# A change to a kernel

A Trainium2 kernel in raw Bass. Each change is traced through the code before it is run; then its result is given, and at the end why.

## The inputs

From the reference program:

~~~python
kernel_name = 'mk_flamingo_gated_d2_seqx_r4_47b527'
~~~

The reference program's inputs, by name, type and shape:

~~~text
x: float32 [16, 128, 512]
ctx_2048: float32 [16, 128, 512]
mask_BxS2_bk0: bool [16, 128]
g_xattn: float32 [2]
g_ffn: float32 [2]
L0_xattn_norm_w: float32 [512]
L0_xattn_wq: float32 [512, 512]
L0_xattn_wk: float32 [512, 512]
L0_xattn_wv: float32 [512, 512]
L0_xattn_wo: float32 [512, 512]
L0_xattn_wg: float32 [512, 512]
L0_ffn_weight: float32 [512, 512]
L0_ffn_bias: float32 [512]
L1_ffn_gate_w: float32 [16, 512]
L1_ffn_expert_bias: float32 [16]
L1_ffn_w1: float32 [16, 512, 352]
L1_ffn_w2: float32 [16, 352, 512]
L1_ffn_w3: float32 [16, 512, 352]
L1_ffn_sw1: float32 [512, 704]
L1_ffn_sw2: float32 [704, 512]
L1_ffn_sw3: float32 [512, 704]
~~~

## The kernel

This version passes the check below. Parts that the changes do not touch are left out, as marked.

~~~python
from contextlib import ExitStack
import concourse.bass as bass
from concourse import mybir
ALU = mybir.AluOpType
ACT = mybir.ActivationFunctionType
AX = mybir.AxisListType
F32 = mybir.dt.float32
F32R = mybir.dt.float32r
BF16 = mybir.dt.bfloat16
U8 = mybir.dt.uint8
U32 = mybir.dt.uint32
I32 = mybir.dt.int32
P = 128
NB, S, D = 16, 128, 512
KC = D // P
GB = 4
NG = NB // GB
GT = GB * S
NH, HD = 16, 32
HQ = P // HD
SCALE0 = float(HD) ** -0.5
# ... lines 22 to 24 left out
E, I, TOPK = 16, 352, 4
# ... lines 26 to 29 left out
NSH = 2
UT = 4
TRIPS = NT // UT
SCALE_STEPS = 11
IC = [P, P, I - 2 * P]
RAW = 2 * KC * I + 3 * D
# ... lines 36 to 42 stand in the diff
    return pe.matmul(out, lhs(1), rhs(0), start=False, stop=last)
def program(nc, x, ctx_in, mask, g_x, g_f, norm_w, wq, wk, wv, wo, wg, fw, fb,
            gate_w, ebias, w1, w2, w3, sw1, sw2, sw3, out):
    with ExitStack() as top:
        def sb(name, shape, dt=F32):
            return top.enter_context(nc.sbuf_tensor(name, shape, dt))
        X = sb("X", [P, NB, D])
# ... lines 50 to 54 left out
        identF = sb("identF", [P, P])
        identB = sb("identB", [P, P], BF16)
        onesF = sb("onesF", [P, P])
        onesB = sb("onesB", [P, P], BF16)
        tg = sb("tg", [P, 4])
        parts = dict(X=X, bst=bst, mean=mean, rstd=rstd, tmp16=tmp16, identF=identF, identB=identB, onesF=onesF,
                     onesB=onesB, nhalf=nhalf, tg=tg)
        parts["rows_d"] = nc.dram_tensor("rows_d", [T_ALL + PADS, D], F32, kind="Internal").ap()
        parts["row_out"] = [top.enter_context(nc.semaphore(f"row_out{b}")) for b in range(GB)]
        for n in ("sw13_in", "sw2_in"):
            parts[n] = top.enter_context(nc.semaphore(n))
        for e in ("pool", "sp", "dve", "act"):
            parts[f"passed_{e}"] = top.enter_context(nc.semaphore(f"passed_{e}"))
# ... lines 68 to 92 left out
def attention_and_ternary(nc, c, x, g_x, g_f, fw, fb, ctx_in, mask, norm_w, wq, wk, wv, wo, wg, sw1, sw2, sw3):
    X, identF = c["X"], c["identF"]
    with ExitStack() as st:
        def sb(name, shape, dt=F32):
            return st.enter_context(nc.sbuf_tensor(name, shape, dt))
        def sem(name):
            return st.enter_context(nc.semaphore(name))
        def bank(name, n):
            return [st.enter_context(nc.psum_tensor(f"{name}{i}", [P, 512], F32)) for i in range(n)]
        W = {n: sb(f"W{n}", [P, 2, KC, D], F32R) for n in "kqv"}
        with ExitStack() as shortly:
            xt0 = shortly.enter_context(nc.sbuf_tensor("columns_first", [P, XT_PAD + 2 * KC * GT], F32R))[:, XT_PAD:]
        XT0 = c["XT0"] = xt0.rearrange("p (h k t) -> p h k t", h=2, k=KC)
        W.update({n: sb(f"W{n}", [P, 2, KC, D], F32R) for n in "go"})
# ... lines 107 to 118 stand in the diff
        kT = sb("kT", [P, 2, KC, 2 * S])
        with ExitStack() as shortly:
# ... lines 121 to 131 stand in the diff
        wT = sb("fwT", [P, KC, D], BF16)
        grow = sb("fgrow", [P, D])
        brow = sb("fbrow", [P, D])
        u = sb("fu", [P, D])
        uT = sb("fuT", [P, D], BF16)
        dg = sb("fdg", [P, P])
        sc = sb("fsc", [P, 2, 4])
        sm = sb("fsm", [P, 4, KC])
# ... lines 140 to 142 left out
        ak, aq = (flat(W["k"][:, :, :, :])[:, n * 4 * D:(n + 1) * 4 * D].rearrange("p (b h d) -> p b h d", b=2, h=2) for n in range(2))
        avT = flat(W["v"][:, :, :, :])[:, 0:4 * D].rearrange("p (b h d) -> p b h d", b=2, h=2)
        as_ = flat(W["q"][:, :, :, :]).rearrange("p (m h d) -> p m h d", m=KC, h=2)
        asg = flat(kT[:, :, :, :]).rearrange("p (m d) -> p m d", m=KC)
        aCX = [CT[:, n, :] for n in range(2)] + [qT[:, 0, :, :].rearrange("p k t -> p (k t)")[:, n * D:(n + 1) * D] for n in range(2)]
# ... lines 148 to 155 stand in the diff
                   v=[X[:, 3 * GB + o_, :] for o_ in range(KC)], g=[t[:, 1, :, :].rearrange("p k t -> p (k t)")[:, h * D:(h + 1) * D] for t in (qT, kT) for h in range(2)],
                   o=[flat_(t)[:, h * D:(h + 1) * D] for t in (pr, pT) for h in range(2)])
        dram = dict(k=wk, q=wq, v=wv, g=wg, o=wo)
# ... lines 159 to 166 stand in the diff
                if word in ("sw", "gt", "mf"):
                    out.append((word, 0))
                    continue
                kind, *nums = word.split(".")
                nums = [int(n) if n.lstrip("-").isdigit() else n for n in nums]
                if kind in TILED:
                    nums[0] += GB * g
                    if not 0 <= nums[0] < NB:
                        continue
                elif kind in ("q", "k"):
# ... lines 177 to 186 stand in the diff
                        continue
                elif kind in ("ra", "rb", "rd"):
                    nums[0] += 2 * g
                    if not 0 <= nums[0] < NB // 2:
                        continue
                    nums[0] += FIRST
                elif kind in ("xa", "xb", "xd"):
                    kind = "r" + kind[1]
                out.append((kind, *nums))
# ... lines 196 to 202 stand in the diff
        plan = steps(start, 0)
        for g in range(NG):
            d = during.get(g, ("",) * 10)
# ... lines 206 to 229 stand in the diff
                   44: "ta.2", 48: "tb.2", 50: "tc.2", 52: "ta.3", 54: "rn.0", 56: "tb.3 rn.1", 58: "tc.3", 60: "rT.0",
                   62: "rT.1"}
        MS = NB * KC
        for m in range(MS):
            b, n = m // KC, m % KC
# ... lines 235 to 244 left out
            if n == 1 and b + 2 < NB:
                text += [f"qh.{b + 2} ks.{b + 2}"]
            if n == KC - 1 and b + GB < NB:
                text += [f"cx.{b + GB}"]
            plan += steps(" ".join(text), NG)
# ... lines 250 to 263 stand in the diff
        def up_to(kinds, sub, n):
            return len([s for s in list(order[kinds])[:max(n, 0)] if s[0] in sub])
        def wait(eng, sem_, n):
            if n > 0:
                eng.wait_ge(sem_, n)
        w_in = {n: sem(f"w_in_{n}") for n in ORDER}
        g_in, nw_in, mask_in, mg_in, b_in, c_in, f_in = (sem(n) for n in (
            "g_in", "nw_in", "mask_in", "mg_in", "b_in", "c_in", "f_in"))
        x_in = [sem(f"x_in{q}") for q in range(NG)]
        zeroed, consts, gates_bc, tg_ready, hg_ready, b_ready = (sem(n) for n in (
            "zeroed", "consts", "gates_bc", "tg_ready", "hg_ready", "b_ready"))
        m_ready, m_tr, m_col = sem("m_ready"), sem("m_tr"), sem("m_col")
# ... lines 276 to 292 stand in the diff
                eng.wait_ge(m_fill, at(M_KINDS, ("aO", b)))
            else:
                eng.wait_ge(as_used, (KC - 1) * b + n + 1)
        def projected(eng, n, t):
            eng.wait_ge(m_fill, at(M_KINDS, (n, t, KC - 1) if n in "qk" else (n, t)))
        with nc.Block() as block:
            @block.sync
            def _(sp):
# ... lines 301 to 308 left out
                def load_masks(g):
                    sp.dma_start(mask_g[:, :, :], mask[g * GB:(g + 1) * GB].rearrange("(a b) m -> a b m", a=1)
                                 .to_broadcast([P, GB, S])).then_inc(mg_in, 16)
# ... lines 312 to 364 left out
            def _(pool):
# ... lines 366 to 378 left out
                def power(i, second):
                    t, nh = c["tmp16"][:, :, scaled[i]], c["nhalf"][:, scaled[i]]
                    src, dst = (6, 5) if second else (4, 3)
                    pool.wait_ge(scales, SCALE_STEPS * i + (10 if second else 7))
                    pool.tensor_tensor(t[:, dst, :], t[:, src, :], nh, ALU.pow).then_inc(powered, 1)
                for s in plan:
# ... lines 385 to 409 left out
                    elif kind == "oP":
                        pool.wait_ge(m_dve, at(BY_DVE, s))
                        pool.tensor_tensor(X[:, t, :], X[:, t, :], upd[:, :], ALU.add).then_inc(added, 1)
                    elif kind == "uT":
                        pool.wait_ge(q_step, U_STEPS * t + 1)
                        pool.wait_ge(b_ready, 1)
                        pool.tensor_tensor(X[:, t, :], X[:, t, :], brow[:, :], ALU.add).then_inc(biased, 1)
                    elif kind == "fm":
                        pool.wait_ge(m_dve, at(BY_DVE, s))
                        pool.wait_ge(biased, t + 1)
                        pool.tensor_tensor(X[:, t, :], X[:, t, :], upd[:, :], ALU.add).then_inc(added, 1)
            @block.tensor
            def _(pe):
                def weight(n):
                    pe.wait_ge(w_in[n], 16 * KC)
                    for kc in range(KC):
                        f = KC * ORDER.index(n) + kc
                        wait(pe, w_hi, f - len(RING) + 1)
                        wait(pe, w_lo, f - len(RING) + 1)
# ... lines 429 to 431 left out
                        i.then_inc(w_tr, 1)
                def transposes(s, tf):
                    kind, t, bk = s[0], s[1], T[(tf - 1) % 2]
                    if kind == "ft":
# ... lines 436 to 441 stand in the diff
                        for k in range(KC):
                            i = pe.transpose(bk[:, k * P:(k + 1) * P], src(k), identF[:, :])
                    i.then_inc(t_fill, 1)
                def project(s, mf):
                    kind, t, bk = s[0], s[1], M[(mf - 1) % 2]
                    if kind in ("q", "k"):
                        a = xT if kind == "q" else cT
                        for k in range(KC):
                            i = mm3(pe, bk[:, 0:2 * S], lambda h: W[kind][:, h, k, s[2] * P:(s[2] + 1) * P],
                                    lambda h: a[:, t % 2, h, k, :], k == 0, k == KC - 1)
# ... lines 452 to 457 stand in the diff
                        w = W["o" if kind == "oP" else kind]
                        cols = slice(t % 2 * S, t % 2 * S + S)
                        for k in range(KC):
                            lhs = {"v": lambda h: cT[:, t // 2 % 2, h, k, cols], "g": lambda h: xT[:, t // 2 % 2, h, k, cols],
                                   "oP": lambda h: oT[:, h, k, :]}[kind]
                            i = mm3(pe, bk[:, :], lhs, lambda h: w[:, h, k, :], k == 0, k == KC - 1)
                    i.then_inc(m_fill, 1)
                pe.wait_ge(consts, 3)
                for s in plan:
# ... lines 467 to 469 left out
                    elif kind == "gt":
                        pe.wait_ge(g_in, 32)
                        pe.matmul(M[0][:, 0:4], c["onesF"][0:1, :], gates[0:1, :], start=True, stop=True).then_inc(gates_bc, 1)
                        pe.wait_ge(m_ready, 1)
                        pe.transpose(M[1][:, 0:NB], mask_f, identF[0:NB, 0:NB]).then_inc(m_tr, 1)
                    elif kind in T_KINDS:
                        tf = at(T_KINDS, s)
                        wait(pe, t_hi, tf - 2)
                        wait(pe, t_lo, up_to(T_KINDS, SPLIT, tf - 2))
# ... lines 479 to 481 left out
                            pe.wait_ge(row_ready, t + 1)
                        elif kind == "aT":
                            pe.wait_ge(ac_in[t % GB], 16 * (t // GB + 1))
                        elif kind == "cT":
# ... lines 486 to 491 stand in the diff
                            pe.wait_ge(consts, 5)
                            pe.wait_ge(f_step, F_STEPS * t + 7)
                        transposes(s, tf)
                    elif kind == "aS":
# ... lines 496 to 507 stand in the diff
                            True, True).then_inc(as_fill, 1)
                    elif kind in ("ap", "aO"):
                        n = s[2] if kind == "ap" else KC - 1
                        m, mf = KC * t + n, at(M_KINDS, ("aO", t))
                        if n == 0:
                            wait(pe, m_act, up_to(M_KINDS, BY_ACT, mf - 2))
                            wait(pe, m_dve, up_to(M_KINDS, BY_DVE, mf - 2))
                            pe.wait_ge(t_lo, at(SPLIT, ("aT", t)))
# ... lines 516 to 518 left out
                        i.then_inc(as_used if kind == "ap" else m_fill, 1)
                    elif kind in M_KINDS:
                        mf = at(M_KINDS, s)
                        wait(pe, m_act, up_to(M_KINDS, BY_ACT, mf - 2))
                        wait(pe, m_dve, up_to(M_KINDS, BY_DVE, mf - 2))
# ... lines 524 to 527 left out
                        if kind in ("q", "k"):
                            n = ORDER.index(kind)
                            pe.wait_ge(w_lo, KC * (n + 1))
                            pe.wait_ge(t_lo, at(SPLIT, ("xT" if kind == "q" else "cT", 2 * t + 1)))
                        elif kind == "v":
                            pe.wait_ge(w_lo, KC * (ORDER.index("v") + 1))
                            pe.wait_ge(t_lo, at(SPLIT, ("cT", t)))
                        elif kind == "g":
                            pe.wait_ge(w_lo, KC * (ORDER.index("g") + 1))
                            pe.wait_ge(t_lo, at(SPLIT, ("xT", t)))
# ... lines 538 to 596 stand in the diff
                    kind, t = s[0], s[1]
                    if kind == "gt":
                        act.wait_ge(gates_bc, 1)
                        act.activation(c["tg"][:, :], M[0][:, 0:4], ACT.Tanh).then_inc(tg_ready, 1)
                    elif kind == "Wh":
# ... lines 602 to 605 left out
                        for kc in s[2:] or range(KC):
                            f = KC * ORDER.index(t) + kc
                            act.wait_ge(w_tr, f + 1)
                            act.activation(W[t][:, 0, kc, :], RING[f % len(RING)][:, :], ACT.Copy, scale=scale_of(t, kc))\
                                .then_inc(w_hi, 1)
                    elif kind in T_KINDS:
                        tf = at(T_KINDS, s)
                        src = T[(tf - 1) % 2][:, :]
                        act.wait_ge(t_fill, tf)
                        if kind == "aT":
# ... lines 616 to 619 left out
                            act.activation(avT[:, t % 2, 0, :], src, ACT.Copy).then_inc(t_hi, 1)
                        elif kind == "rT":
                            projected(act, "g", NB - 1)
                            projected(act, "oP", NB - 1)
                            act.activation(XT0[:, 0, :, t * P:(t + 1) * P], src.rearrange("p (k n) -> p k n", k=KC), ACT.Copy)\
                                .then_inc(t_hi, 1)
                        elif kind in SPLIT:
                            wait(act, m_fill, max(at(M_KINDS, (n, b)) for n in "gv" for b in (t // 2 * 2 - 4, t // 2 * 2 - 3)))
# ... lines 628 to 636 stand in the diff
                                act.wait_ge(t_fill, at(T_KINDS, ("ft", KC - 1)))
                            act.activation(uT[:, :], src, ACT.Copy, bias=-ROUND).then_inc(t_hi, 1)
                        else:
                            act.activation(wT[:, :, t * P:(t + 1) * P],
                                           src.bitcast(BF16)[:, 0:D].rearrange("p (k n) -> p k n", k=KC), ACT.Copy)\
                                .then_inc(t_hi, 1)
                    elif kind in BY_ACT:
                        mf = at(M_KINDS, s)
# ... lines 645 to 652 stand in the diff
                        else:
                            wait(act, s_out, 8 * (2 * t - 2))
                            act.activation((qT if kind == "q" else kT)[:, t % 2, s[2], :], src[:, 0:2 * S], ACT.Copy)\
                                .then_inc(m_act, 1)
                    elif kind == "rn":
# ... lines 658 to 664 stand in the diff
                        act.wait_ge(a_shift, 1 if t < fresh[0].stop else 2)
                        if t < 2:
                            act.wait_ge(t_fill, at(T_KINDS, ("xT", NB - 2 + t)))
                        else:
# ... lines 669 to 671 left out
                    elif kind == "qh":
# ... lines 673 to 677 left out
                        act.activation(aq[:, t % 2, 0, :], axn[:, t % 2, :], ACT.Copy).then_inc(aq_hi, 1)
                    elif kind == "ag":
# ... lines 680 to 682 left out
                        act.activation(asg[:, n, :], RING[n][:, :], ACT.Sigmoid, scale=SCALE1)
                        if t:
                            summed(act, m - KC)
                        act.activation(as_[:, n, 0, :], RING[n][:, :], ACT.Sigmoid, scale=SCALE1).then_inc(as_hi, 1)
# ... lines 687 to 706 stand in the diff
            def _(dve):
                def scale_step(i, n, *instrs):
                    for instr in instrs:
                        instr.then_inc(scales, 1)
# ... lines 711 to 780 left out
                for s in plan:
# ... lines 782 to 813 left out
                    elif kind == "aO":
                        mf = at(M_KINDS, s)
# ... lines 816 to 831 left out
                    elif kind in SPLIT:
                        tf = at(T_KINDS, s)
                        dve.wait_ge(t_hi, tf)
# ... lines 835 to 838 left out
                    elif kind in STATS:
                        if kind == "sx":
                            dve.wait_ge(x_in[t // GB], 16)
                        else:
                            dve.wait_ge(added, at(X_UPD, ("oP" if kind == "st" else "fm", t)))
                        dve.bn_stats(c["bst"][:, t, :], X[:, t, :]).then_inc(seen, 1)
# ... lines 845 to 850 left out
                    elif kind == "rd":
                        scale_d(t)
                    elif kind == "nm":
                        wait(dve, t_fill, at(T_KINDS, ("xT", t - 2)))
# ... lines 855 to 868 stand in the diff
                        mf = at(M_KINDS, s)
# ... lines 870 to 876 stand in the diff
                        dve.wait_ge(m_fill, mf)
                        dve.wait_ge(m_act, at(BY_ACT, ("fg", KC - 1)))
                        wait(dve, added, at(X_UPD, s) - 1)
                        dve.scalar_tensor_tensor(out=upd[:, :], in0=M[(mf - 1) % 2][:, :], scalar=sc[:, t % 2, 1:2],
                                                 in1=grow[:, :], op0=ALU.mult, op1=ALU.mult).then_inc(m_dve, 1)
                    elif kind == "u":
                        quantise(t)
# ... lines 884 to 890 stand in the diff
                        wait(dve, p_exp, t - 1)
# ... lines 892 to 905 stand in the diff
                        dve.tensor_tensor(lo_, o[:, :], hi_.bitcast(F32), ALU.subtract).then_inc(o_lo, 1)
def experts(nc, c, gate_w, ebias, w1, w2, w3, sw1, sw2, sw3, out):
    rows_d = c["rows_d"]
    with ExitStack() as st:
        def sb(name, shape, dt=F32):
            return st.enter_context(nc.sbuf_tensor(name, shape, dt))
        m = dict(meta=sb("m_meta", [1, META], I32),
                 pos=sb("m_pos", [P, NB, 8]), vals=sb("m_vals", [P, NB, TOPK, 3]), rows_d=rows_d, out_rows=out.rearrange("b p d -> (b p) d"),
                 stored=st.enter_context(nc.semaphore("stored")),
                 first=sb("m_first", [P, 2, D]), g_in=[st.enter_context(nc.semaphore(f"g_in{b}")) for b in range(UT)],
                 rowid=sb("m_rowid", [P, NT + UT], U32), wgt=sb("m_wgt", [P, NT + 3]),
                 W13=sb("m_W13", [P, 2, KC, 2, I], F32R), W2=sb("m_W2", [P, 2, 3, D], F32R))
        with ExitStack() as shortly:
            m["raw"] = shortly.enter_context(nc.sbuf_tensor("m_raw", [P, 2, RAW], F32))
# ... lines 920 to 942 left out
def routing_and_shared_expert(nc, c, m, gate_w, ebias, w1, w2, w3, sw1, sw2, sw3):
    X = c["X"]
    with ExitStack() as st:
        def sb(name, shape, dt=F32):
            return st.enter_context(nc.sbuf_tensor(name, shape, dt))
        def sem(name):
            return st.enter_context(nc.semaphore(name))
        def bank(name, n):
            return [st.enter_context(nc.psum_tensor(f"{name}{i}", [P, 512], F32)) for i in range(n)]
# ... lines 952 to 959 left out
        A, B, Y = bank("eA", 2), bank("eB", 2), bank("eY", 2)
        T = Y
# ... lines 962 to 1017 left out
        cols = spare_cols[:, 5 * E:6 * E]
# ... lines 1019 to 1027 left out
        w13_in, w2_in, w_hi, w_lo = sem("ew13_in"), sem("ew2_in"), sem("ew_hi"), sem("ew_lo")
# ... lines 1029 to 1032 left out
        NU = NSH * NG
# ... lines 1034 to 1041 left out
        def part(b, n):
            q1, q3, q2 = (r1, r3, r2) if b else c["shared_raw"]
            raw, dst, pp, ks = ((q1, W1[b], P, slice(0, KC)), (q3, W3[b], P, slice(0, KC)), (q2, W2[b], P, slice(0, 2)),
                                (q2, W2[b], IC[2], slice(2, 3)))[n]
            return raw[0:pp, ks, :], dst[0:pp, 0, ks, :], dst[0:pp, 1, ks, :]
        def wait(eng, s_, n):
            if n > 0:
                eng.wait_ge(s_, n)
        with nc.Block() as block:
            @block.sync
            def _(sp):
                def load_second():
                    b = 1
                    cols = slice(b * I, (b + 1) * I)
# ... lines 1056 to 1134 left out
            def _(pe):
# ... lines 1136 to 1158 left out
                def hidden(q, halves=(0, 1)):
# ... lines 1160 to 1166 left out
                    cols = slice(ch * P, ch * P + IC[ch])
# ... lines 1168 to 1343 left out
            def _(dve):
# ... lines 1345 to 1355 left out
                gm, gr, gs = grp[:, 0, :, :], grp[:, 1, :, :], grp[:, 2, :, :]
# ... lines 1357 to 1359 left out
                filled, begin, passed, both, cand, col = (spare_cols[:, n * E:(n + 1) * E] for n in range(6))
                here, nxt, half = (col[:, n:n + 1] for n in (4, 5, 6))
# ... lines 1362 to 1445 left out
                def table_rows():
# ... lines 1447 to 1449 left out
                    weight, slot, hi, lo = (m["vals"][:, :, :, n] for n in (2, 0, 1, 2))
# ... lines 1451 to 1542 left out
                dve.tensor_tensor(fold, c["identF"][0:2 * E, 0:E], c["identF"][0:2 * E, E:2 * E], ALU.add).then_inc(g_lo, 1)
# ... lines 1544 to 1603 left out
def expert_tiles(nc, c, m, w1, w2, w3):
    identF = c["identF"]
    with ExitStack() as st:
        def sb(name, shape, dt=F32):
            return st.enter_context(nc.sbuf_tensor(name, shape, dt))
        def sem(name):
            return st.enter_context(nc.semaphore(name))
        def bank(name, n):
            return [st.enter_context(nc.psum_tensor(f"{name}{i}", [P, 512], F32)) for i in range(n)]
# ... lines 1613 to 1618 left out
        xT = sb("t_xT", [P, 2, 2, KC, P], F32R)
# ... lines 1620 to 1633 left out
        with nc.Block() as block:
# ... lines 1635 to 1745 left out
            def _(act):
# ... lines 1747 to 1751 left out
                def y_out(b):
                    act.activation(ys[:, (b - 1) % UT, :], Y[(b - 1) % 2][:, :], ACT.Copy,
                                   scale=wcol[:, (b - 1) % UT:(b - 1) % UT + 1]).then_inc(y_evac, 1)
# ... lines 1755 to 1865 left out
~~~

## The check

Each version is built for the chip and then run in the instruction-level simulator with its race detector on. The run must end, and the outputs must be finite and agree with the reference within bounds. A version can fail by a data race, a semaphore race, a deadlock, NaN or inf, wrong values, a read of memory that it has not written, or a refusal by the build. The simulator fills memory that was never written with NaN and refuses most reads of bytes that still belong to an earlier tile.

## Change 1, to the kernel above

~~~diff
--- before.py
+++ after.py
@@ -36,7 +36,7 @@
 AT_FIRST, AT_NEXT, AT_PLACE, AT_USE = 0, NT + 1, 2 * NT + 1, 3 * NT + 2
 AT_ONE, AT_TWO, AT_TRIPS = AT_USE + TRIPS, AT_USE + TRIPS + 1, AT_USE + TRIPS + 2
 META = AT_TRIPS + 1
-EARLY, XT_PAD, ROWS_PAD = 2, 2560, 432
+EARLY, XT_PAD, ROWS_PAD, RAW_PAD = 2, 2560, 560, 2 * P
 def mm3(pe, out, lhs, rhs, first, last):
     pe.matmul(out, lhs(0), rhs(0), start=first, stop=False)
     pe.matmul(out, lhs(0), rhs(1), start=False, stop=False)
@@ -107,12 +107,12 @@
         nw = sb("nw", [P, KC])
         hg = sb("hg", [P, 1])
         mcol = sb("mcol", [P, NB])
-        mrow = sb("mrow", [P, GB, S], BF16)
+        mrow = sb("mrow", [P, 2, S], BF16)
         mask_g = sb("mask_g", [P, GB, S], U8)
         CT = sb("CT", [P, 2, D])
         xn = sb("xn", [P, 2, D])
         with ExitStack() as shortly:
-            sraw = shortly.enter_context(nc.sbuf_tensor("shared_raw", [P, P + RAW], F32))
+            sraw = shortly.enter_context(nc.sbuf_tensor("shared_raw", [P, RAW_PAD + RAW], F32))[:, RAW_PAD - P:]
         xT = sb("xT", [P, 2, 2, KC, 2 * S], F32R)
         cT = sb("cT", [P, 2, 2, KC, 2 * S], F32R)
         qT = sb("qT", [P, 2, KC, 2 * S])
@@ -121,11 +121,11 @@
             rows = shortly.enter_context(nc.sbuf_tensor("rows_first", [P, ROWS_PAD + GB * D], F32))[:, ROWS_PAD:]
         rows = c["rows"] = rows.rearrange("p (b d) -> p b d", b=GB)
         va = sb("va", [P, NH, HD])
-        gs = sb("gs", [P, 2, D])
+        gs = sb("gs", [P, D])
         pr = sb("pr", [P, 2, HQ, S])
-        pT = sb("pT", [P, 2, HQ, S])
+        pT = sb("pT", [P, HQ, HQ, S])
         mx, neg = sb("mx", [P, 2, HQ]), sb("neg", [P, 2, HQ])
-        sums, some, rec = sb("sums", [P, 2, NH]), sb("some", [P, 2, NH]), sb("rec", [P, 2, NH])
+        sums, some = sb("sums", [P, 2, NH]), sb("some", [P, 2, NH])
         o = sb("o", [P, D])
         oT = sb("oT", [P, 2, KC, S], F32R)
         upd = sb("upd", [P, D])
@@ -148,8 +148,7 @@
         axn = xn
         s13 = sraw[:, P:P + 2 * KC * I].rearrange("p (j k i) -> p j k i", j=2, k=KC)
         c["shared_raw"] = (s13[:, 0, :, :], s13[:, 1, :, :], sraw[:, P + 2 * KC * I:P + RAW].rearrange("p (k d) -> p k d", k=3))
-        T, M, SC = bank("T", 2), bank("M", 2), bank("SC", 2)
-        O, REC = bank("O", 1)[0], bank("REC", 1)[0]
+        T, M, SC = bank("T", 2), bank("M", 2), bank("SC", HQ)
         mask_f = dg[0:NB, :]
         flat_ = lambda t: t[:, :, :, :].rearrange("p b j m -> p (b j m)")
         raw = dict(k=[X[:, GB + o_, :] for o_ in range(KC)], q=[X[:, 2 * GB + o_, :] for o_ in range(KC)],
@@ -159,8 +158,8 @@
         ORDER = "kqvgo"
         def scale_of(n, kc):
             return nw[:, kc:kc + 1] if n in "qg" else hg[:, 0:1] if n == "o" else 1.0
-        NU, NH2 = NB * HQ, 2 * NB
-        TILED = ("xT", "cT", "v", "g", "rc", "bc", "on", "oT", "oP", "st", "sf", "sx", "nm", "mk", "u", "uT", "fm")
+        NU = NB * HQ
+        TILED = ("xT", "cT", "v", "g", "S", "rc", "bc", "pv", "oT", "oP", "st", "sf", "sx", "nm", "mk", "u", "uT", "fm")
         def steps(text, g):
             out = []
             for word in text.split():
@@ -177,10 +176,6 @@
                     nums[0] += 2 * g
                     if nums[0] >= NB // 2:
                         continue
-                elif kind in ("Sa", "Sb", "pv"):
-                    nums[0] += 2 * GB * g
-                    if nums[0] >= NH2:
-                        continue
                 elif kind in ("sm", "pT"):
                     nums[0] += NQ * g
                     if nums[0] >= NU:
@@ -196,7 +191,7 @@
             return out
         NQ, FIRST = GB * HQ, 3
         start = ("W.k Wh.k Wl.k mf cT.0 cT.1 gt W.q Wh.q Wl.q sx.0 sx.1 sx.2 sx.3 xa.0 k.0.0 k.0.1 W.v Wh.v Wl.v.0.1 xb.0 Wl.v.2.3 "
-                 "k.0.2 k.0.3 xd.0 nm.0 nm.1 W.g Wh.g.0.1.2 Wl.g.0 xT.0 xT.1 Wh.g.3 Wl.g.1.2.3 mk.0 mk.1 mk.2 mk.3 q.0.0 q.0.1 nm.2 nm.3 "
+                 "k.0.2 k.0.3 xd.0 nm.0 nm.1 W.g Wh.g.0.1.2 Wl.g.0 xT.0 xT.1 Wh.g.3 Wl.g.1.2.3 mk.0 q.0.0 q.0.1 nm.2 nm.3 "
                  "W.o Wh.o Wl.o q.0.2 q.0.3 ")
         during = {0: ("sx.4 sx.5 sx.6 sx.7", "xa.1", "fq.0 xb.1", "xd.1", "ft.0 fq.1 fg.0", "ft.1 fq.2 fg.1",
                       "sx.8 sx.9 ft.2 sx.10 sx.11 fg.2", "fq.3 sx.12 sx.13 sx.14 sx.15 xa.2", "ft.3 xb.2 fg.3", "xd.2")}
@@ -206,24 +201,23 @@
             if g == NG - 1:
                 break
             plan += steps(
-                f"Sa.0 xT.2 Sb.0 sm.0 sm.1 v.0 st.-2 st.-1 cT.2 ra.-1 xT.3 {d[0]} g.0 rb.-1 pT.0 cT.3 q.1.0 rd.-1 Sa.1 pT.1 Sb.1 "
-                f"sm.2 sm.3 mk.4 q.1.1 u.-2 {d[1]} pv.0 q.1.2 sf.-4 sf.-3 pT.2 uT.-2 u.-1 {d[2]} q.1.3 Sa.2 pT.3 rc.0 Sb.2 sm.4 sm.5 "
-                f"fm.-2 bc.0 pv.1 on.0 oT.0 k.1.0 uT.-1 {d[3]} k.1.1 pT.4 {d[4]} v.1 fm.-1 Sa.3 pT.5 Sb.3 sm.6 sm.7 mk.5 "
-                f"k.1.2 nm.4 nm.5 pv.2 k.1.3 pT.6 sf.-2 {d[5]} g.1 oP.0 Sa.4 pT.7 rc.1 Sb.4 sm.8 sm.9 "
-                f"xT.4 sf.-1 v.2 bc.1 pv.3 on.1 oT.1 pT.8 {d[6]} cT.4 g.2 xT.5 Sa.5 pT.9 Sb.5 sm.10 sm.11 mk.6 "
-                f"oP.1 cT.5 st.0 pv.4 q.2.0 pT.10 {d[7]} q.2.1 Sa.6 pT.11 rc.2 Sb.6 sm.12 sm.13 "
-                f"q.2.2 nm.6 nm.7 bc.2 pv.5 on.2 oT.2 {d[8]} q.2.3 st.1 pT.12 v.3 {d[9]} ra.0 Sa.7 pT.13 Sb.7 sm.14 sm.15 mk.7 "
-                f"k.2.0 rb.0 pv.6 k.2.1 rd.0 u.0 pT.14 uT.0 u.1 g.3 pT.15 rc.3 oP.2 bc.3 pv.7 on.3 oT.3 fm.0 k.2.2 uT.1 k.2.3 fm.1 "
-                f"oP.3 ", g)
+                f"S.0 pv.-1 sm.0 v.0 oT.-1 xT.2 xT.3 sm.1 oP.-1 pT.0 mk.1 {d[0]} g.0 pT.1 sm.2 q.1.0 st.-2 st.-1 cT.2 sm.3 ra.-1 q.1.1 "
+                f"cT.3 rb.-1 {d[1]} pT.2 q.1.2 rd.-1 {d[2]} pT.3 rc.0 q.1.3 u.-2 sf.-4 sf.-3 uT.-2 u.-1 bc.0 fm.-2 "
+                f"S.1 pv.0 sm.4 v.1 oT.0 uT.-1 {d[3]} sm.5 oP.0 pT.4 mk.2 {d[4]} g.1 pT.5 sm.6 fm.-1 k.1.0 sm.7 k.1.1 nm.4 nm.5 pT.6 sf.-2 {d[5]} k.1.2 "
+                f"pT.7 rc.1 k.1.3 xT.4 sf.-1 bc.1 "
+                f"S.2 pv.1 sm.8 v.2 oT.1 xT.5 cT.4 sm.9 oP.1 pT.8 mk.3 {d[6]} g.2 pT.9 sm.10 q.2.0 cT.5 st.0 sm.11 q.2.1 {d[7]} pT.10 q.2.2 "
+                f"nm.6 nm.7 pT.11 rc.2 q.2.3 bc.2 "
+                f"S.3 pv.2 sm.12 v.3 oT.2 {d[8]} sm.13 oP.2 {d[9]} pT.12 st.1 mk.4 ra.0 g.3 pT.13 sm.14 rb.0 k.2.0 sm.15 rd.0 k.2.1 pT.14 u.0 k.2.2 "
+                f"pT.15 rc.3 uT.0 u.1 k.2.3 bc.3 fm.0 uT.1 fm.1 ", g)
         plan += steps(
-            "Sa.0 xT.2 Sb.0 sm.0 sm.1 v.0 st.-2 st.-1 cT.2 ra.-1 xT.3 g.0 rb.-1 pT.0 cT.3 cx.0 cx.1 q.1.0 rd.-1 Sa.1 pT.1 Sb.1 "
-            "sm.2 sm.3 q.1.1 u.-2 pv.0 q.1.2 sf.-4 sf.-3 pT.2 uT.-2 u.-1 q.1.3 Sa.2 pT.3 rc.0 Sb.2 sm.4 sm.5 "
-            "fm.-2 bc.0 pv.1 on.0 oT.0 k.1.0 uT.-1 k.1.1 pT.4 v.1 fm.-1 Sa.3 pT.5 Sb.3 sm.6 sm.7 cx.2 cx.3 "
-            "k.1.2 pv.2 k.1.3 pT.6 sf.-2 g.1 oP.0 Sa.4 pT.7 rc.1 Sb.4 sm.8 sm.9 "
-            "sf.-1 v.2 bc.1 pv.3 on.1 oT.1 pT.8 ta.0 tb.0 g.2 Sa.5 pT.9 Sb.5 sm.10 sm.11 tc.0 an.0 qh.0 ks.0 "
-            "oP.1 st.0 pv.4 g.3 pT.10 Sa.6 pT.11 rc.2 Sb.6 sm.12 sm.13 an.1 qh.1 ks.1 "
-            "bc.2 pv.5 on.2 oT.2 st.1 pT.12 v.3 Sa.7 pT.13 Sb.7 sm.14 sm.15 ra.0 "
-            "oP.2 rb.0 pv.6 pT.14 rc.3 aS.0.0 pT.15 aT.0 rd.0 bc.3 pv.7 on.3 oT.3 u.0 aS.0.1 ag.0.0 aT.1 aS.0.2 ag.0.1 "
+            "S.0 pv.-1 sm.0 v.0 oT.-1 xT.2 xT.3 sm.1 oP.-1 pT.0 mk.1 g.0 pT.1 sm.2 q.1.0 st.-2 st.-1 cT.2 sm.3 ra.-1 q.1.1 "
+            "cT.3 cx.0 cx.1 rb.-1 pT.2 q.1.2 rd.-1 pT.3 rc.0 q.1.3 u.-2 sf.-4 sf.-3 uT.-2 u.-1 bc.0 fm.-2 "
+            "S.1 pv.0 sm.4 v.1 oT.0 uT.-1 sm.5 oP.0 pT.4 mk.2 g.1 pT.5 sm.6 fm.-1 k.1.0 sm.7 k.1.1 pT.6 sf.-2 k.1.2 "
+            "pT.7 rc.1 k.1.3 cx.2 cx.3 sf.-1 bc.1 "
+            "S.2 pv.1 sm.8 v.2 oT.1 sm.9 oP.1 pT.8 mk.3 ta.0 tb.0 pT.9 sm.10 g.2 tc.0 sm.11 pT.10 an.0 qh.0 ks.0 st.0 "
+            "pT.11 rc.2 bc.2 "
+            "S.3 pv.2 sm.12 v.3 oT.2 sm.13 oP.2 pT.12 st.1 ra.0 g.3 pT.13 sm.14 rb.0 sm.15 an.1 qh.1 ks.1 pT.14 rd.0 u.0 aS.0.0 "
+            "pT.15 rc.3 aT.0 bc.3 pv.3 oT.3 aS.0.1 ag.0.0 aT.1 aS.0.2 ag.0.1 "
             "oP.3 uT.0 u.1 fm.0 ", NG - 1)
         between = {2: "uT.-3", 3: "sf.-4", 4: "fm.-3 st.-2", 6: "st.-1", 8: "ra.-1 sf.-3", 10: "rb.-1", 12: "rd.-1 u.-2", 17: "uT.-2",
                    18: "u.-1", 20: "fm.-2", 23: "uT.-1", 25: "sf.-2", 26: "fm.-1", 28: "sw", 30: "sf.-1", 32: "ta.1", 34: "tb.1", 36: "tc.1",
@@ -250,14 +244,13 @@
         plan += steps("rn.2 rn.3", NG)
         fresh = [slice(0, 3 * GB), slice(3 * GB, NB), slice(0, 2 * GB), slice(2 * GB, 3 * GB)]
         scaled = [slice(0, GB), slice(GB, 2 * GB), slice(2 * GB, NB)] + [slice(2 * p, 2 * p + 2) for p in range(NB // 2)]
-        SPLIT, T_KINDS = ("xT", "cT", "aT", "rT"), ("xT", "cT", "aT", "rT", "pT", "uT", "ft")
-        BY_ACT, BY_DVE = ("q", "k", "g", "fg"), ("v", "oP", "fm", "aO")
+        SPLIT, T_KINDS = ("xT", "cT", "aT", "rT"), ("xT", "cT", "aT", "rT", "pT", "bc", "uT", "ft")
+        BY_ACT, BY_DVE = ("q", "k", "g", "fg"), ("v", "pv", "oP", "fm", "aO")
         M_KINDS, X_UPD, STATS = BY_ACT + BY_DVE, ("oP", "fm"), ("sx", "st", "sf")
-        PV = ("pv", "bc")
         order = {}
         for kinds in ((k,) for k in {s[0] for s in plan}):
             order[kinds] = {s: i + 1 for i, s in enumerate([s for s in plan if s[0] in kinds])}
-        for kinds in (SPLIT, T_KINDS, BY_ACT, BY_DVE, M_KINDS, X_UPD, STATS, PV):
+        for kinds in (SPLIT, T_KINDS, BY_ACT, BY_DVE, M_KINDS, X_UPD, STATS):
             order[kinds] = {s: i + 1 for i, s in enumerate([s for s in plan if s[0] in kinds])}
         def at(kinds, s):
             return order[kinds].get(s, 0)
@@ -276,17 +269,15 @@
         w_tr, w_hi, w_lo = sem("w_tr"), sem("w_hi"), sem("w_lo")
         seen, scales, powered, x_norm, mrow_ready = (sem(n) for n in ("seen", "scales", "powered", "x_norm", "mrow_ready"))
         t_fill, t_hi, t_lo, m_fill, m_act, m_dve = (sem(n) for n in ("t_fill", "t_hi", "t_lo", "m_fill", "m_act", "m_dve"))
-        s_half, s_fill, s_out, p_exp, pv = (sem(n) for n in ("s_half", "s_fill", "s_out", "p_exp", "pv"))
-        o_norm, r_out, o_hi, o_lo = (sem(n) for n in ("o_norm", "r_out", "o_hi", "o_lo"))
+        s_fill, s_out, p_exp = (sem(n) for n in ("s_fill", "s_out", "p_exp"))
+        o_norm, o_hi, o_lo = (sem(n) for n in ("o_norm", "o_hi", "o_lo"))
         added, biased, q_step, f_step, some_ok = (sem(n) for n in ("added", "biased", "q_step", "f_step", "some_ok"))
         ac_in = [sem(f"ac_in{n}") for n in range(GB)]
         a_norm, aq_hi, ak_hi, aq_lo, as_fill, as_hi, as_lo, as_used, a_scales, a_powered, a_seen, a_shift = (sem(n) for n in (
             "a_norm", "aq_hi", "ak_hi", "aq_lo", "as_fill", "as_hi", "as_lo", "as_used", "a_scales", "a_powered", "a_seen", "a_shift"))
         row_ready = sem("row_ready")
         U_STEPS, F_STEPS, A_STEPS = 6, 8, 7
-        RING = SC + [O, REC]
-        def col_of(j, r):
-            return (j // 2 * 2 + r % 2) * HQ + r // 2 * 2 + j % 2
+        RING = SC
         def summed(eng, m):
             b, n = m // KC, m % KC
             if n == KC - 1:
@@ -436,6 +427,10 @@
                         for k in range(KC):
                             i = pe.transpose(bk[:, :].bitcast(BF16)[:, k * P:(k + 1) * P], uT[:, k * P:(k + 1) * P],
                                              c["identB"][:, :])
+                    elif kind == "bc":
+                        for j in range(KC):
+                            i = pe.transpose(bk[:, j * P:(j + 1) * P],
+                                             o[:, j * P:(j + 1) * P], identF[:, :])
                     else:
                         src = {"rT": lambda k: rows[:, t, k * P:(k + 1) * P], "aT": lambda k: aCX[t % GB][:, k * P:(k + 1) * P], "xT": lambda k: xn[:, t % 2, k * P:(k + 1) * P], "cT": lambda k: CT[:, t % 2, k * P:(k + 1) * P],
                                "pT": lambda k: pr[:, t % 2, k, :], "uT": lambda k: u[:, k * P:(k + 1) * P]}[kind]
@@ -452,6 +447,11 @@
                     elif kind == "fm":
                         for k in range(KC):
                             i = pe.matmul(bk[:, :], uT[:, k * P:(k + 1) * P], wT[:, k, :], start=k == 0, stop=k == KC - 1)
+                    elif kind == "pv":
+                        for j in range(KC):
+                            for r in range(HQ):
+                                i = pe.matmul(bk[r * HD:(r + 1) * HD, j * S:(j + 1) * S], va[:, j * HQ + r, :],
+                                              pT[:, r, j, :], start=True, stop=True)
                     elif kind == "fg":
                         i = pe.matmul(bk[:, 0:P], c["onesF"][:, :], dg[:, :], start=True, stop=True)
                     else:
@@ -486,6 +486,8 @@
                             pe.wait_ge(c_in, 16 * (t // 2 + 1))
                         elif kind == "pT":
                             pe.wait_ge(p_exp, t + 1)
+                        elif kind == "bc":
+                            pe.wait_ge(o_norm, t + 1)
                         elif kind == "uT":
                             pe.wait_ge(q_step, U_STEPS * (t + 1))
                         else:
@@ -496,12 +498,8 @@
                         n, m = s[2], KC * t + s[2]
                         if n == 0:
                             pe.wait_ge(aq_lo, t + 1)
-                        if m < 2:
-                            pe.wait_ge(p_exp, NU - 1 + m)
-                        elif m == 2:
-                            pe.wait_ge(o_norm, 2 * NB)
-                        elif m == 3:
-                            pe.wait_ge(r_out, NB)
+                        if m < KC:
+                            pe.wait_ge(p_exp, NU - HQ + m + 1)
                         else:
                             pe.wait_ge(as_hi, m - KC + 1)
                         mm3(pe, RING[m % KC][:, :], lambda h: aq[:, t % 2, h, n * P:(n + 1) * P], lambda h: ak[:, t % 2, h, :],
@@ -538,59 +536,33 @@
                         elif kind == "oP":
                             pe.wait_ge(w_lo, KC * (ORDER.index("o") + 1))
                             pe.wait_ge(o_lo, t + 1)
+                        elif kind == "pv":
+                            pe.wait_ge(t_hi, at(T_KINDS, ("pT", HQ * t + HQ - 1)))
+                            pe.wait_ge(m_dve, at(BY_DVE, ("v", t)))
                         elif kind == "fm":
                             pe.wait_ge(t_hi, at(T_KINDS, ("uT", t)))
                             pe.wait_ge(t_hi, at(T_KINDS, ("ft", KC - 1)))
                         else:
                             pe.wait_ge(f_step, F_STEPS * (t + 1))
                         project(s, mf)
-                    elif kind in ("Sa", "Sb"):
-                        b, half, late = t // 2, t % 2, kind == "Sb"
-                        cols = slice(b % 2 * S, b % 2 * S + S)
-                        if not late:
-                            if t == 0:
-                                pe.wait_ge(consts, 5)
-                                pe.wait_ge(w_hi, KC * len(ORDER))
-                                pe.wait_ge(w_lo, KC * len(ORDER))
-                            wait(pe, p_exp, 2 * t)
-                            if half == 0:
-                                pe.wait_ge(mrow_ready, b + 1)
-                                pe.wait_ge(m_act, max(at(BY_ACT, (n, b // 2, KC - 1)) for n in "qk"))
-                            for e, bk in enumerate(SC):
-                                pe.matmul(bk[:, :].rearrange("p (j m) -> p j m", j=HQ), c["onesB"][e * HD:e * HD + 1, :],
-                                          mrow[e * HD:e * HD + 1, b % GB:b % GB + 1, :].to_broadcast([1, HQ, S]),
-                                          start=True, stop=False)
-                        else:
-                            pe.wait_ge(s_half, 2 * t + 2)
-                        for jj in range(2):
-                            for e, bk in enumerate(SC):
-                                r, slot = (2 * late + e) * HD, 2 * late + jj
-                                i = pe.matmul(bk[:, slot * S:(slot + 1) * S], qT[r:r + HD, b // 2 % 2, 2 * half + jj, cols],
-                                              kT[r:r + HD, b // 2 % 2, 2 * half + jj, cols], start=False, stop=slot == HQ - 1)
-                                if jj:
-                                    i.then_inc(s_fill if late else s_half, 1)
-                    elif kind == "pv":
-                        b, half = t // 2, t % 2
-                        pe.wait_ge(t_hi, at(T_KINDS, ("pT", 2 * t + 1)))
-                        if half == 0:
-                            pe.wait_ge(m_dve, at(BY_DVE, ("v", b)))
-                            wait(pe, o_norm, 2 * b)
-                        for jj in range(2):
-                            j = 2 * half + jj
-                            for r in range(HQ):
-                                i = pe.matmul(O[r * HD:(r + 1) * HD, j * S:(j + 1) * S], va[:, j * HQ + r, :],
-                                              pT[:, r % 2, r // 2 * 2 + jj, :], start=True, stop=True)
-                        i.then_inc(pv, 1)
-                    elif kind == "bc":
-                        pe.wait_ge(o_norm, 2 * t + 1)
-                        wait(pe, r_out, t)
+                    elif kind == "S":
+                        cols = slice(t % 2 * S, t % 2 * S + S)
+                        if t == 0:
+                            pe.wait_ge(consts, 5)
+                            pe.wait_ge(w_hi, KC * len(ORDER))
+                            pe.wait_ge(w_lo, KC * len(ORDER))
+                        wait(pe, p_exp, HQ * t)
+                        pe.wait_ge(mrow_ready, t + 1)
+                        pe.wait_ge(m_act, max(at(BY_ACT, (n, t // 2, KC - 1)) for n in "qk"))
+                        for r in range(HQ):
+                            pe.matmul(SC[r][:, :].rearrange("p (j m) -> p j m", j=KC), c["onesB"][r * HD:r * HD + 1, :],
+                                      mrow[r * HD:r * HD + 1, t % 2:t % 2 + 1, :].to_broadcast([1, KC, S]), start=True, stop=False)
                         for j in range(KC):
                             for r in range(HQ):
-                                at_ = col_of(j, r)
-                                i = pe.matmul(REC[r * HD:(r + 1) * HD, j * S:(j + 1) * S],
-                                              rec[:, t % 2, at_:at_ + 1].to_broadcast([P, HD]), identF[:, :],
-                                              start=True, stop=True)
-                        i.then_inc(pv, 1)
+                                i = pe.matmul(SC[r][:, j * S:(j + 1) * S], qT[r * HD:(r + 1) * HD, t // 2 % 2, j, cols],
+                                              kT[r * HD:(r + 1) * HD, t // 2 % 2, j, cols], start=False, stop=j == KC - 1)
+                                if j == KC - 1:
+                                    i.then_inc(s_fill, 1)
             @block.scalar
             def _(act):
                 for s in plan:
@@ -628,9 +600,12 @@
                             wait(act, m_fill, max(at(M_KINDS, (n, t // 2 - 2, KC - 1)) for n in "qk"))
                             dst = (xT if kind == "xT" else cT)[:, t // 2 % 2, 0, :, t % 2 * S:(t % 2 + 1) * S]
                             act.activation(dst, src.rearrange("p (k t) -> p k t", k=KC), ACT.Copy).then_inc(t_hi, 1)
+                        elif kind == "bc":
+                            wait(act, o_lo, t)
+                            act.activation(o[:, :], src, ACT.Copy).then_inc(t_hi, 1)
                         elif kind == "pT":
-                            wait(act, pv, at(PV, ("pv", t // 2 - 1)))
-                            act.activation(pT[:, t % 2, :, :].rearrange("p j m -> p (j m)"), src, ACT.Copy).then_inc(t_hi, 1)
+                            wait(act, m_fill, at(M_KINDS, ("pv", t // HQ - 1)))
+                            act.activation(pT[:, t % HQ, :, :].rearrange("p j m -> p (j m)"), src, ACT.Copy).then_inc(t_hi, 1)
                         elif kind == "uT":
                             wait(act, m_fill, at(M_KINDS, ("fm", t - 1)))
                             if t == 0:
@@ -645,8 +620,8 @@
                         src = M[(mf - 1) % 2][:, :]
                         act.wait_ge(m_fill, mf)
                         if kind == "g":
-                            wait(act, m_dve, at(BY_DVE, ("oP", t - 2)))
-                            act.activation(gs[:, t % 2, :], src, ACT.Tanh, scale=0.5).then_inc(m_act, 1)
+                            wait(act, m_dve, at(BY_DVE, ("oP", t - 1)))
+                            act.activation(gs[:, :], src, ACT.Tanh, scale=0.5).then_inc(m_act, 1)
                         elif kind == "fg":
                             act.activation(grow[:, t * P:(t + 1) * P], src[:, 0:P], ACT.Copy, scale=c["tg"][:, 2:3])\
                                 .then_inc(m_act, 1)
@@ -658,7 +633,7 @@
                         act.wait_ge(a_shift, 3)
                         act.wait_ge(m_dve, at(BY_DVE, ("oP", NB - 1)))
                         act.wait_ge(t_fill, at(T_KINDS, ("pT", NU - 1)))
-                        act.wait_ge(pv, at(PV, ("pv", NH2 - 1)))
+                        act.wait_ge(m_fill, at(M_KINDS, ("pv", NB - 1)))
                         act.activation(rows[:, t, :], X[:, t, :], ACT.Identity, scale=c["rstd"][:, t:t + 1],
                                        bias=c["mean"][:, t:t + 1]).then_inc(row_ready, 1)
                     elif kind == "an":
@@ -687,20 +662,16 @@
                     elif kind == "sm":
                         act.wait_ge(s_out, 2 * t + 2)
                         wait(act, t_fill, at(T_KINDS, ("pT", t - 2)))
-                        wait(act, o_norm, 2 * (t // HQ) - 3)
+                        wait(act, o_norm, t // HQ - 1)
                         if t < 2:
                             act.wait_ge(w_tr, KC * len(ORDER))
                         for slot in range(HQ):
-                            at_ = t % HQ * HQ + slot
-                            i = act.activation(pr[:, t % 2, slot, :], SC[t % 2][:, slot * S:(slot + 1) * S], ACT.Exp, scale=SCALE0,
+                            at_ = slot * HQ + t % HQ
+                            i = act.activation(pr[:, t % 2, slot, :], SC[t % HQ][:, slot * S:(slot + 1) * S], ACT.Exp, scale=SCALE0,
                                                bias=neg[:, t % 2, slot:slot + 1], accum_out=sums[:, t // HQ % 2, at_:at_ + 1])
                         i.then_inc(p_exp, 1)
-                    elif kind == "bc":
-                        act.wait_ge(pv, at(PV, s))
-                        wait(act, o_lo, t)
-                        act.activation(o[:, :], REC[:, :], ACT.Copy).then_inc(r_out, 1)
                     elif kind == "oT":
-                        act.wait_ge(o_norm, 2 * t + 2)
+                        act.wait_ge(m_dve, at(BY_DVE, ("pv", t)))
                         wait(act, m_fill, at(M_KINDS, ("oP", t - 1)))
                         act.activation(oT[:, 0, :, :].rearrange("p k t -> p (k t)"), o[:, :], ACT.Copy).then_inc(o_hi, 1)
             @block.vector
@@ -855,14 +826,14 @@
                         dve.tensor_scalar(xn[:, t % 2, :], X[:, t, :], c["mean"][:, t:t + 1], c["rstd"][:, t:t + 1],
                                           ALU.subtract, ALU.mult).then_inc(x_norm, 1)
                     elif kind == "mk":
-                        wait(dve, s_fill, 4 * (t - GB) + 4)
+                        wait(dve, s_fill, HQ * (t - 1))
                         dve.wait_ge(mg_in, 16 * (t // GB + 1))
-                        dve.tensor_scalar(mrow[:, t % GB:t % GB + 1, :], mask_g[:, t % GB:t % GB + 1, :],
+                        dve.tensor_scalar(mrow[:, t % 2:t % 2 + 1, :], mask_g[:, t % GB:t % GB + 1, :],
                                           -1.0, -MASKED, ALU.add, ALU.mult).then_inc(mrow_ready, 1)
                     elif kind == "v":
                         mf = at(M_KINDS, s)
                         dve.wait_ge(m_fill, mf)
-                        wait(dve, pv, at(PV, ("pv", 2 * t - 1)))
+                        wait(dve, m_fill, at(M_KINDS, ("pv", t - 1)))
                         dve.tensor_scalar(va[:, :, :], M[(mf - 1) % 2][:, :].rearrange("p (h d) -> p h d", h=NH),
                                           mcol[:, t:t + 1], None, ALU.mult).then_inc(m_dve, 1)
                     elif kind == "oP":
@@ -870,7 +841,7 @@
                         dve.wait_ge(m_fill, mf)
                         dve.wait_ge(m_act, at(BY_ACT, ("g", t)))
                         wait(dve, added, at(X_UPD, s) - 1)
-                        dve.scalar_tensor_tensor(out=upd[:, :], in0=gs[:, t % 2, :], scalar=1.0, in1=M[(mf - 1) % 2][:, :],
+                        dve.scalar_tensor_tensor(out=upd[:, :], in0=gs[:, :], scalar=1.0, in1=M[(mf - 1) % 2][:, :],
                                                  op0=ALU.add, op1=ALU.mult).then_inc(m_dve, 1)
                     elif kind == "fm":
                         mf = at(M_KINDS, s)
@@ -884,7 +855,7 @@
                     elif kind == "fq":
                         ternary(t)
                     elif kind == "sm":
-                        bk = SC[t % 2][:, :].rearrange("p (j m) -> p j m", j=HQ)
+                        bk = SC[t % HQ][:, :].rearrange("p (j m) -> p j m", j=HQ)
                         dve.wait_ge(s_fill, t + 1)
                         dve.tensor_reduce(mx[:, t % 2, :], bk, AX.X, ALU.max).then_inc(s_out, 1)
                         dve.wait_ge(s_out, 2 * t + 1)
@@ -892,14 +863,15 @@
                         dve.tensor_scalar(neg[:, t % 2, :], mx[:, t % 2, :], MASKED / 10, -SCALE0, ALU.max, ALU.mult).then_inc(s_out, 1)
                     elif kind == "rc":
                         dve.wait_ge(p_exp, HQ * t + HQ)
-                        wait(dve, pv, at(PV, ("bc", t - 2)))
+                        wait(dve, o_lo, t)
                         dve.tensor_scalar(some[:, t % 2, :], sums[:, t % 2, :], 0.5, None, ALU.max).then_inc(some_ok, 1)
                         dve.wait_ge(some_ok, t + 1)
-                        dve.reciprocal(rec[:, t % 2, :], some[:, t % 2, :]).then_inc(o_norm, 1)
-                    elif kind == "on":
-                        dve.wait_ge(pv, at(PV, ("pv", 2 * t + 1)))
-                        dve.wait_ge(r_out, t + 1)
-                        dve.tensor_tensor(o[:, :], O[:, :], o[:, :], ALU.mult).then_inc(o_norm, 1)
+                        dve.reciprocal(o[:, :].rearrange("p (h d) -> p h d", h=NH), some[:, t % 2, :].unsqueeze(2).to_broadcast([P, NH, HD])).then_inc(o_norm, 1)
+                    elif kind == "pv":
+                        mf = at(M_KINDS, s)
+                        dve.wait_ge(m_fill, mf)
+                        dve.wait_ge(t_hi, at(T_KINDS, ("bc", t)))
+                        dve.tensor_tensor(o[:, :], M[(mf - 1) % 2][:, :], o[:, :], ALU.mult).then_inc(m_dve, 1)
                     elif kind == "oT":
                         hi_, lo_ = (oT[:, h, :, :].rearrange("p k t -> p (k t)") for h in range(2))
                         dve.wait_ge(o_hi, t + 1)
~~~

### Trace

1. The diff in order.
 - Pads: ROWS_PAD 432→560, RAW_PAD 256 added.
 - Tensors: `mrow` 4→2 slots, `gs` 2→1, `pT` 2→4, `rec` gone.
 - PSUM: `SC` 2→4 banks, `O` and `REC` gone, RING = SC.
 - Plan: `Sa/Sb`→`S`, `on` gone, `bc` becomes a T kind, `pv` an M/DVE kind, all trip texts rewritten.
 - Semaphores: `s_half`, `pv`, `r_out` gone; `o_norm` now counts 1 per tile.
 - PE: new `bc`, `pv`, `S`; `aS` waits change.
 - ACT: `bc`, `pT`, `g`, `rn`, `sm`, `oT`. DVE: `mk`, `v`, `oP`, `sm`, `rc`, `pv`.

2. Banks: T 2 + M 2 + SC 4 = 8, the whole PSUM, as 2+2+2+1+1 was.

3. Aliased storage. `mrow` loses 2*128*2 = 512 bytes, so everything after it up to `gs` moves down 512. `sraw` starts at RAW_PAD-P = 128 floats = 512 bytes later: same absolute address. ROWS_PAD grows 128 floats: `rows` also stays. What lies under them changes. The used part of `sraw` covers 256..4608 floats from `xT`, so all of `xT` above 256 and `cT` 0..512; before it reached `cT` 0..384. Both are inside `cT` buffer 0, whose last reader is pair 6. `rows` covers 560..2608 floats after `kT`: `gs` (512..1024), `pr` (1024..2048), `pT` 2048..2608, that is slot 0 and 48 floats of slot 1. `rn` waits for `("oP", NB - 1)` on m_dve (gs), `("pT", NU - 1)` on t_fill (pr) and `("pv", NB - 1)` on m_fill (pT). Each reader is named.

4. Space. Growth is -512 (mrow) -2048 (gs) +4096 (pT) -128 (rec) = +1408 bytes. Printed sum: X and constants 34320; five W 81920; nw..xn 9300; xT,cT,qT,kT 49152; va..upd 24896; wT..sm 11872; together 211460. Lines 50-54 hold bst, mean, rstd, tmp16, nhalf, about 1 KiB if sized by their visible indexing; lines 140-142 are left out. The Trainium skill's SBUF page gives about 208 KiB usable = 212992. Roughly 0.5 KiB remains. This is tight, and the exact total cannot be formed, but nothing printed exceeds the limit.

5. `S`. For r = 0..3 a one-row bf16 mask matmul opens SC[r] over 512 columns, then j = 0..3 add K=32 products with start=False. Row tile r writes only bank r, so does any bank see two row tiles? No. The Trainium skill's PSUM page forbids different row tiles in one bank at once; removing `s_half` is harmless here. s_fill rises four per tile, in r order. `sm` t = 4b+r waits t+1 and reads SC[r]. Reuse: `wait(pe, p_exp, HQ * t)`, S.1 waits 4, S.15 waits 60: all exps of the previous tile. First use: w_hi and w_lo at KC*5 free the RING banks.

6. Mask rows. `mk` t overwrites slot t%2 last read by S t-2, complete at s_fill 4(t-1); that is the wait. mk.1 waits 0, mk.2 waits 4, mk.15 waits 56. Every text puts mk.t+1 after S.t and before S.t+1; mk.4 at the end of group g is the next group's first. mask_g reload sits in left-out lines: it needs mk.3 consumed, and mk.4 needs it; whether another load queues behind it cannot be told.

7. Head indexing. `at_ = slot * HQ + t % HQ` = 4j+r. `o` as (h d) gets 1/sum of head h for each query row. Transposing chunk j gives partition r*32+d, column query. `pv` writes `bk[r*HD.., j*S..]` from `va[:, j*HQ+r]` and `pT[:, r, j]`: same layout, same head. Its matmuls use all rows and separate quadrants; start=True clears only bits, and nothing accumulates.

8. Life of `o`. rc t waits o_lo t, so tile t-1's low split has read it. PE bc waits o_norm t+1; ACT copies T back after t_fill tf; DVE pv waits m_fill and t_hi of bc t, multiplies in place, increments m_dve; ACT oT waits that m_dve; DVE low part waits o_hi. Does PE still read when ACT overwrites? t_fill is on the last transpose, and matmuls finish in order. Closed. `sums[b%2]`: sm waits o_norm b-1, that is rc b-2. `some` is read before o_norm, which PE, ACT and DVE pass on.

9. Counters. bc increments t_fill once and t_hi once, via its own ACT branch. pv increments m_fill in `project` and m_dve in its DVE branch. The orders are recomputed from the plan, so T and M parity agree on all engines. `bc` has its own PE wait, so it does not fall into the f_step else.

10. `pT` and `pr`. ACT pT t waits pv t//4-1: pT.4 waits pv.0, earlier in plan. sm t waits pT t-2: sm.2 follows pT.0, sm.3 follows pT.1, sm.10 follows pT.8. The weight staging slices take the first 1024 floats of the larger `pT`, still in bounds.

11. Deadlock in the texts. Group trip: pv.-1 needs bc.3 and pT.15 from the group before; oT.-1, oP.-1, then g.0, whose ACT wait is oP t-1. g.1 follows oP.0, g.3 follows oP.2. v t waits pv t-1, printed before it each time. S.2 needs q.1.3 and k.1.3; both precede. xT.4 needs g.1, v.1, q.0, k.0; all precede. q.2.0 waits s_out 16, sm.7, earlier. nm.4 follows d[3], which has xd.1. fm.0 follows fg.3 in d[8]. Negative tiles are dropped by TILED's range test; pv.3 of the last group is tile 15, followed by oT.3 and oP.3.

12. Ends. aS m<4 waits p_exp 61+m, exactly sm 60+m on SC[m]. cx.2 and cx.3 overwrite qT buffer 0; they follow S.1 of the last group, tile 13, its last reader. s_fill is still four per tile, so unchanged users of it keep their meaning. qh.0 follows k.7's four parts.

13. Forecast: no certain fault found. The riskiest new access is ACT's rewrite of `o` from the T bank, closed by `act.wait_ge(t_fill, tf)` and DVE's `t_hi` wait. Residual doubt lies in the narrow SBUF total and the unprinted mask loader.

Verdict before the run: it passes the check (chance of passing: 78 in 100).

### Result

The version passed the check. It also gave the right result on a Trainium2 chip.

## Why change 1 passed

A near version failed with a data race:

~~~text
PsumBankConflict: PSUM bank conflict (core 0): PE WRITE(SC) and the earlier DVE READ(SC) both use PSUM bank 4, partitions 0-31, and nothing orders them: the earlier instruction is DVE instruction #85 and engine PE is only synchronized with DVE instructions through #84.
Prior Instruction I-6752 : DVE TensorReduce wait:S[s_fill]>=5 out=[dt.float32@mx_set:[[8, 128], [1, 4]]] in=[dt.float32@SC_set:[[2048, 128], [1024, 2], [128, 2], [1, 128]]] op=AluOpType.max axis=AxisListType.X  update:S[s_out]++1
[cut]
~~~

From that version to this one (the hunks that bear on the fault; 6 others are left out):

~~~diff
--- before.py
+++ after.py
@@ -149,6 +149,5 @@
         s13 = sraw[:, P:P + 2 * KC * I].rearrange("p (j k i) -> p j k i", j=2, k=KC)
         c["shared_raw"] = (s13[:, 0, :, :], s13[:, 1, :, :], sraw[:, P + 2 * KC * I:P + RAW].rearrange("p (k d) -> p k d", k=3))
-        T, M = bank("T", 2), bank("M", 2)
-        SC = st.enter_context(nc.psum_tensor("SC", [P, HQ, 512], F32))
+        T, M, SC = bank("T", 2), bank("M", 2), bank("SC", HQ)
         mask_f = dg[0:NB, :]
         flat_ = lambda t: t[:, :, :, :].rearrange("p b j m -> p (b j m)")
@@ -508,5 +500,5 @@
                             pe.wait_ge(aq_lo, t + 1)
                         if m < KC:
-                            pe.wait_ge(p_exp, NU - 1 + m % 2)
+                            pe.wait_ge(p_exp, NU - HQ + m + 1)
                         else:
                             pe.wait_ge(as_hi, m - KC + 1)
@@ -555,24 +547,20 @@
                         project(s, mf)
                     elif kind == "S":
-                        b, half = t // 2, t % 2
-                        cols = slice(b % 2 * S, b % 2 * S + S)
+                        cols = slice(t % 2 * S, t % 2 * S + S)
                         if t == 0:
                             pe.wait_ge(consts, 5)
                             pe.wait_ge(w_hi, KC * len(ORDER))
                             pe.wait_ge(w_lo, KC * len(ORDER))
-                        wait(pe, p_exp, 2 * (t - 1))
-                        if half == 0:
-                            pe.wait_ge(mrow_ready, b + 1)
-                            pe.wait_ge(m_act, max(at(BY_ACT, (n, b // 2, KC - 1)) for n in "qk"))
-                        scores = SC[:, :, half * 2 * S:(half + 1) * 2 * S]
+                        wait(pe, p_exp, HQ * t)
+                        pe.wait_ge(mrow_ready, t + 1)
+                        pe.wait_ge(m_act, max(at(BY_ACT, (n, t // 2, KC - 1)) for n in "qk"))
                         for r in range(HQ):
-                            pe.matmul(scores[:, r, :].rearrange("p (j m) -> p j m", j=2), c["onesB"][r * HD:r * HD + 1, :],
-                                      mrow[r * HD:r * HD + 1, b % 2:b % 2 + 1, :].to_broadcast([1, 2, S]), start=True, stop=False)
-                        for jj in range(2):
+                            pe.matmul(SC[r][:, :].rearrange("p (j m) -> p j m", j=KC), c["onesB"][r * HD:r * HD + 1, :],
+                                      mrow[r * HD:r * HD + 1, t % 2:t % 2 + 1, :].to_broadcast([1, KC, S]), start=True, stop=False)
+                        for j in range(KC):
                             for r in range(HQ):
-                                rows_ = slice(r * HD, (r + 1) * HD)
-                                i = pe.matmul(scores[:, r, jj * S:(jj + 1) * S], qT[rows_, b // 2 % 2, 2 * half + jj, cols],
-                                              kT[rows_, b // 2 % 2, 2 * half + jj, cols], start=False, stop=jj == 1)
-                                if jj and r >= 2:
+                                i = pe.matmul(SC[r][:, j * S:(j + 1) * S], qT[r * HD:(r + 1) * HD, t // 2 % 2, j, cols],
+                                              kT[r * HD:(r + 1) * HD, t // 2 % 2, j, cols], start=False, stop=j == KC - 1)
+                                if j == KC - 1:
                                     i.then_inc(s_fill, 1)
             @block.scalar
@@ -679,7 +667,6 @@
                             act.wait_ge(w_tr, KC * len(ORDER))
                         for slot in range(HQ):
-                            (j, r), col = head_of(t, slot), t // 2 % 2 * 2 * S + slot % 2 * S
-                            at_ = j * HQ + r
-                            i = act.activation(pr[:, t % 2, slot, :], SC[:, r, col:col + S], ACT.Exp, scale=SCALE0,
+                            at_ = slot * HQ + t % HQ
+                            i = act.activation(pr[:, t % 2, slot, :], SC[t % HQ][:, slot * S:(slot + 1) * S], ACT.Exp, scale=SCALE0,
                                                bias=neg[:, t % 2, slot:slot + 1], accum_out=sums[:, t // HQ % 2, at_:at_ + 1])
                         i.then_inc(p_exp, 1)
@@ -869,8 +856,7 @@
                         ternary(t)
                     elif kind == "sm":
-                        half = t // 2 % 2
-                        bk = SC[:, t % 2:t % 2 + 3:2, half * 2 * S:(half + 1) * 2 * S].rearrange("p r (j m) -> p r j m", j=2)
+                        bk = SC[t % HQ][:, :].rearrange("p (j m) -> p j m", j=HQ)
                         dve.wait_ge(s_fill, t + 1)
-                        dve.tensor_reduce(mx[:, t % 2, :].rearrange("p (r j) -> p r j", r=2), bk, AX.X, ALU.max).then_inc(s_out, 1)
+                        dve.tensor_reduce(mx[:, t % 2, :], bk, AX.X, ALU.max).then_inc(s_out, 1)
                         dve.wait_ge(s_out, 2 * t + 1)
                         wait(dve, p_exp, t - 1)
~~~

The easiest place to break is the reuse of the score banks. `S` for tile t opens all four `SC` banks with start=True matmuls, and DVE's `tensor_reduce` and ACT's Exp of the previous tile must have finished reading them by then. The version keeps one bank per row tile r, and `sm` t reads only `SC[t % HQ]`. `wait(pe, p_exp, HQ * t)` then holds PE until every `sm` of the earlier tiles has done its Exp. ACT's `act.wait_ge(s_out, 2 * t + 2)` puts each Exp behind the DVE reduce, so that one wait also covers the DVE reads.

The near version put two half-tiles in different columns of the same banks: `scores = SC[:, :, half * 2 * S:(half + 1) * 2 * S]`, with `wait(pe, p_exp, 2 * (t - 1))`. That let `S` t start while the two `sm` of the previous half could still be reading. The message shows a DVE reduce that waits `s_fill` >=5 (`sm` 4, half-tile 2) against a PE write to bank 4; the writer is likely `S.3`, whose wait was p_exp 4, covering only `sm` 0 to 3. Columns differ, the bank does not. The deciding rule, from the message and the Trainium skill's PSUM page, is that order is owed by bank and quadrant, not by address.

The trace in hindsight. The forecast was right. Step 5 decided it: "S.1 waits 4, S.15 waits 60: all exps of the previous tile". It did not spell out that the DVE reduce is covered through `s_out`.

Step 3 holds in "so all of `xT` above 256": `shared_raw` uses RAW = 2*4*352 + 3*512 = 4352 floats from 256, ending at 4608, and `xT` holds 4096, which does give `cT` 0..512. 

Step 4 rested on left-out lines 50 to 54 and 140 to 142, step 6 on the left-out calls of `load_masks`, whose body is printed; the pass settles both doubts, and the chip run agrees.

To carry over. When a PSUM score buffer is re-split among tiles, check that the writer's wait covers every reader of the same bank, the DVE reduce as well as the ACT read, even where the columns are disjoint.
